# A change to a kernel

A Trainium2 kernel in raw Bass. Each change is traced through the code before it is run; then its result is given, and at the end why.

## The inputs

The reference program's inputs, by name, type and shape:

~~~text
x: float32 [4, 256, 256]
ctx_512: float32 [4, 256, 64]
mask_SxS2_bk1: bool [256, 256]
mask_BxS2_bf0: bool [4, 256]
L0_xattn_Wq: float32 [64, 64]
L0_xattn_bq: float32 [64]
L0_xattn_Wk: float32 [64, 64]
L0_xattn_bk: float32 [64]
L0_ffn_classifier_w: float32 [12, 256]
L0_ffn_e_score_correction_bias: float32 [12]
L0_ffn_gate_w: float32 [8, 128, 256]
L0_ffn_up_w: float32 [8, 128, 256]
L0_ffn_down_w: float32 [8, 256, 128]
L1_ffn_gate_w: float32 [256, 8]
L1_ffn_up_w: float32 [256, 1024]
L1_ffn_down_w: float32 [1024, 256]
L1_ffn_expert_weight: float32 [256, 256]
L1_ffn_ln_gamma: float32 [256]
L1_ffn_ln_beta: float32 [256]
L2_xattn_q_norm_w: float32 [256]
L2_xattn_k_norm_w: float32 [64]
L2_xattn_w_out: float32 [256, 256]
L2_ffn_Wgate: float32 [32, 256]
L2_ffn_Wg: float32 [32, 256, 128]
L2_ffn_Wu: float32 [32, 256, 128]
L2_ffn_Wd: float32 [32, 128, 256]
L3_ffn_gate_w: float32 [8, 256]
L3_ffn_expert_w: float32 [8, 256, 256]
L3_ffn_expert_b: float32 [8, 256]
~~~

## The kernel

This version passes the check below. Parts that the changes do not touch are left out, as marked.

~~~python
from contextlib import ExitStack
import numpy as np
import concourse.bass as bass
from concourse import mybir
F32 = mybir.dt.float32
F32R = mybir.dt.float32r
BF16 = mybir.dt.bfloat16
I32 = mybir.dt.int32
U8 = mybir.dt.uint8
U32 = mybir.dt.uint32
ALU = mybir.AluOpType
ACT = mybir.ActivationFunctionType
AX_X = mybir.AxisListType.X
P = 128
B, S, H = 4, 256, 256
TOK = B * S
TILES = TOK // P
HALF = TOK // 2
CTX = 64
# ... lines 20 to 26 stand in the diff
G_BANK, U_BANK, W_BANK, LOGIT_BANK = 4, 5, 6, 7
# ... lines 28 to 32 left out
    def __init__(self, eng, sem):
        self.eng, self.sem, self.n = eng, sem, 0
    def mark(self, ins):
        ins.then_inc(self.sem, 1)
        self.n += 1
    def join(self):
        self.eng.wait_ge(self.sem, self.n)
    def step(self, ins):
        self.mark(ins)
        self.join()
def product3(pe, out, parts, start, stop):
    ins = None
    for n, (Lh, Ll, Rh, Rl) in enumerate(parts):
        first, last = n == 0, n == len(parts) - 1
        pe.matmul(out, Lh, Rh, start=start and first, stop=False, skip_group_check=True)
        pe.matmul(out, Lh, Rl, start=False, stop=False, skip_group_check=True)
        ins = pe.matmul(out, Ll, Rh, start=False, stop=stop and last, skip_group_check=True)
    return ins
TURNS = ("f0", "a1", "f1", "a2", "o2", "f2", "a3", "f3")
def z_at(tag, n):
    return TILES * TURNS.index(tag) + n
# ... lines 54 to 60 stand in the diff
        self.R = 4 * D + 2
        self.scale = D ** -0.5
# ... lines 63 to 75 stand in the diff
        def sb(name, shape, dt=F32):
            return ctx.enter_context(nc.sbuf_tensor(name, list(shape), dt))
        sems = {}
        def sem(name):
            if name not in sems:
                sems[name] = ctx.enter_context(nc.semaphore(name))
            return sems[name]
        ps = ctx.enter_context(nc.psum_tensor("ps", [P, 8, 512], F32))
        x = sb("x", [P, TILES, H])
        z = sb("z", [P, TILES, H])
        zh = sb("zh", [P, 2, TOK], F32R)
        zl = sb("zl", [P, 2, TOK], F32R)
# ... lines 88 to 100 left out
        v16 = sb("v16", [P, TILES, 4, 32])
# ... lines 102 to 109 stand in the diff
        wl = sb("wl", [P, 2, 1024], F32R)
# ... lines 111 to 121 left out
        bias3l = sb("bias3l", [8, H], F32R)
        one = sb("one", [P, 1])
# ... lines 124 to 131 stand in the diff
        mT = sb("mT", [32, 2, 2, P], F32R)
        att = sb("att", [P, 2, 2, 16 * 9 + 8])
        attr = sb("attr", [P, 2, 16])
# ... lines 135 to 140 stand in the diff
        acc = pair_of(ef, 0, n=TOK)
        hh, hl = (pair_of(qf, at) for at in (0, 1024))
# ... lines 143 to 146 left out
        gp = sb("gp", [P, TILES, 32])
        gw = sb("gw", [P, TILES, 32])
# ... lines 149 to 152 left out
        mv = sb("mv", [P, TILES, 2])
        rstd = sb("rstd", [P, TILES])
        var = sb("var", [P, TILES])
        root = sb("root", [P, TILES])
        nmx = sb("nmx", [P, TILES])
        rsum = sb("rsum", [P, TILES])
        kst8 = nc.dram_tensor("kst8", [32, 8, TOK], F32).ap()
        kst16 = nc.dram_tensor("kst16", [64, 4, TOK], F32).ap()
        wsc = {L: nc.dram_tensor(f"wsc{L}", [ROUTED[L], 2, TOK], F32).ap() for L in (0, 2)}
        rh = [router_h[:, :, ROUTER_AT[L]:ROUTER_AT[L] + ROUTED[L]] for L in range(4)]
# ... lines 163 to 175 stand in the diff
        def b3(pair):
# ... lines 177 to 179 left out
        def _(sp):
            def load(dst, src, s):
                sp.dma_start(dst, src).then_inc(sem(s), 16)
# ... lines 183 to 185 left out
            load(cosr[:, :, :], a["cos"], "l_ctx")
            load(sinr[:, :, :], a["sin"], "l_ctx")
# ... lines 188 to 195 stand in the diff
            load(bias3[:, :], a["bias3"], "l_dense")
            load(bias0[:, :], a["bias0"].partition_broadcast(P), "l_rows")
# ... lines 198 to 209 left out
            def experts(L):
                pk = a[f"experts{L}"]
                def raw_load(pair, eb):
                    sp.dma_start(raw[:, eb, 0:WCOLS[L]], pk[2 * pair + eb, :, :]).then_inc(sem(f"f{L}_raw{eb}"), 16)
# ... lines 214 to 219 stand in the diff
                raw_load(0, 0)
                raw_load(0, 1)
                if gated:
                    sp.wait_ge(sem(f"f{L}_wlo"), 1)
                    sp.dma_start(wsc[L][:, :, :], wT[0:ROUTED[L], :, :].bitcast(F32)).then_inc(sem(f"f{L}_wsc"), 16)
# ... lines 225 to 227 left out
                with sp.Fori(1, NEXP[L] // 2) as pair:
                    for eb in (0, 1):
                        sp.wait_ge(sem(f"f{L}_split{eb}"), pair)
                        raw_load(pair, eb)
                        if gated:
# ... lines 233 to 268 stand in the diff
            attention(1)
# ... lines 270 to 273 left out
            sp.wait_ge(sem("a_st1"), grouped[3].unit0 + grouped[3].units)
# ... lines 275 to 285 left out
            sp.wait_ge(sem("stored"), 16 * TILES)
        @block.gpsimd
        def _(pool):
            c = Chain(pool, sem("pool_step"))
# ... lines 290 to 299 stand in the diff
            pool.tensor_copy(v16[:, :, :, 0:16], ctxt[:, :, :].rearrange("p t (k d) -> p t k d", d=16)
# ... lines 301 to 312 left out
            def experts(L):
# ... lines 314 to 316 left out
                    pool.wait_ge(sem("k16_stored"), 64)
                else:
                    pool.wait_ge(sem(f"f{L-1}_down"), 2 * NEXP[L - 1])
                def split(pair, eb, peeled):
# ... lines 321 to 326 left out
                    pool.tensor_tensor(wl[:, eb, 0:cols], raw[:, eb, 0:cols], wh[:, eb, 0:cols].bitcast(F32),
                                       ALU.subtract).then_inc(sem(f"f{L}_split{eb}"), 1)
                split(0, 0, True)
                split(0, 1, True)
# ... lines 331 to 339 stand in the diff
                pool.wait_ge(sem(f"f3_raw{eb}"), 16 * (pair // 2 + 1))
# ... lines 341 to 344 left out
                pool.tensor_tensor(wl[:, eb, :], raw[:, eb, :], wh[:, eb, :].bitcast(F32),
# ... lines 346 to 357 stand in the diff
                pe.wait_ge(sem("l_ctxT"), 48)
# ... lines 359 to 377 left out
                pe.wait_ge(sem("lo_ready"), bank_at(f"f{L}", 4))
# ... lines 379 to 385 left out
            def experts(L):
# ... lines 387 to 455 left out
                for i in range(4):
                    if L == 1:
                        pe.wait_ge(sem("f1_moe_read"), i + 1)
                    for t in (2 * i, 2 * i + 1):
                        for hb in (0, 1):
                            ins = pe.transpose(ps[:, 4 + i, (t % 2) * H + hb * P:(t % 2) * H + (hb + 1) * P],
                                               acc[:, hb, t * P:(t + 1) * P], ident[:, :])
# ... lines 463 to 478 stand in the diff
# ... lines 479 to 481 left out
                    if not hd.causal:
# ... lines 483 to 501 stand in the diff
                def scores(U, tt):
                    n, k = divmod(U, KJ)
                    if U >= 1:
                        pe.wait_ge(sem(f"a_e{tt}"), hd.unit0 + U)
                    bank = ST_BANK + 2 * tt
                    kt = k_of(n, k, tt * P, (tt + 1) * P)
                    if hd.causal and tt == 1:
                        pe.matmul(ps[:, bank, :], kt, q_of(n, 4 * k, 4 * k + 4, P, S), start=True, stop=False,
                                  skip_group_check=True)
                        ins = pe.matmul(ps[:, bank, :], identb[:, :], mask_k[:, :], start=False, stop=True,
                                        skip_group_check=True)
                    else:
                        for i in (0, 1):
                            ins = pe.matmul(ps[:, bank + i, :], kt, q_of(n, 4 * k + 2 * i, 4 * k + 2 * i + 2),
                                            start=True, stop=not hd.causal, skip_group_check=True)
                            if hd.causal:
                                ins = pe.matmul(ps[:, bank + i, :].rearrange("p (h s) -> p h s", s=S)[:, :, 0:P],
                                                identb[:, :], mask_k[:, 0:S], start=False, stop=True,
                                                skip_group_check=True)
                    ins.then_inc(sem(f"a_st{tt}"), 1)
                def values(U):
                    n, k = divmod(U, KJ)
                    b, j = divmod(n, 2)
                    if U >= 1:
                        pe.wait_ge(sem("a_ot"), hd.unit0 + U)
                    pe.wait_ge(sem("a_e0"), hd.unit0 + U + 1)
                    pe.wait_ge(sem("a_e1"), hd.unit0 + U + 1)
                    for tt in (0, 1):
                        vt = v[:, 2 * b + tt, j * KJ + k, :]
                        for i in (0, 1):
                            cg = 2 * tt + i
                            o = ps[32 * cg:32 * cg + 32, OT_BANK, :]
                            if hd.causal and tt == 1:
                                o = o.rearrange("p (h s) -> p h s", s=S)[:, :, P:S]
                                r = e[:, U % 2, 1, i * S:(i + 1) * S]
                            else:
                                r = e[:, U % 2, tt, i * 512:(i + 1) * 512]
                            ins = pe.matmul(o, vt, r, start=True, stop=True)
                    ins.then_inc(sem("a_pv"), 1)
                def gather(U):
                    pe.wait_ge(sem("a_ot"), hd.unit0 + U + 1)
# ... lines 543 to 545 left out
                    for st in (0, 1):
                        o = ps[:, SUM_BANK, st * 4 * d1:(st + 1) * 4 * d1].rearrange("p (i g d) -> p i g d", i=2, g=2)
                        rows = 64 if hd.causal and st == 0 else P
                        for g in (0, 1):
                            ins = pe.matmul(o[:, :, g, :], ot[0:rows, U % 2, g * S + st * P:g * S + st * P + P],
                                            sel[0:rows, :], start=st == 0 and g == 0, stop=st == 1 and g == 1,
                                            skip_group_check=True)
                    ins.then_inc(sem("a_sum"), 1)
                def turn_max(n, gathered):
                    pe.wait_ge(sem("a_max"), hd.chunk0 + (n + 1) * KJ * hd.chunks)
                    if gathered:
                        pe.wait_ge(sem("a_att"), hd.unit0 + gathered)
# ... lines 558 to 590 stand in the diff
                    for t in (2 * i, 2 * i + 1):
                        tok = slice(t * P, (t + 1) * P)
# ... lines 593 to 596 left out
            def experts3():
                for pair in range(4):
# ... lines 599 to 602 left out
                    for t in range(TILES):
# ... lines 604 to 606 left out
                        tok = slice(t * P, (t + 1) * P)
                        o = ps[:, n % 4, :]
                        pe.matmul(o, ones2[:, :], b3(pair), start=True, stop=False, skip_group_check=True)
                        parts = [(zh[:, j, tok], zl[:, j, tok], wh[:, eb, j * 512:(j + 1) * 512],
# ... lines 611 to 643 stand in the diff
                    for hf in (0, 1):
                        act.wait_ge(sem("a0_proj"), 2 * m + hf + 1)
# ... lines 646 to 657 left out
            def experts(L):
                gated = L != 1
                n_pair = NEXP[L] // 2
                def pair_units(pair, first):
                    for k in range(4):
# ... lines 663 to 668 left out
                        act.activation(sg[:, hf, :], ps[:, G_BANK if gated else G_BANK + hf, :],
# ... lines 670 to 675 stand in the diff
                        if not early:
                            act.wait_ge(sem(f"f{L}_down"), unit - 1)
                        act.copy(hh[:, hf, :], hm[:, hf, :]).then_inc(sem(f"f{L}_hh"), 1)
                if L == 0:
                    act.wait_ge(sem("k8_stored"), 64)
# ... lines 681 to 684 left out
                act.copy(acc[:, 0, :].rearrange("p (a b) -> p a b", a=2), ps[:, 0:2, :]).then_inc(sem(f"f{L}_acc"), 1)
# ... lines 686 to 692 stand in the diff
                            if sU >= 2:
                                act.wait_ge(sem("a_pv"), hd.unit0 + sU - 1)
                            if hd.causal and tt == 1:
                                dst, src = e[:, sU % 2, 1, 0:512], ps[:, ST_BANK + 2, :]
                            else:
# ... lines 698 to 724 stand in the diff
                    act.activation(ef[:, 3072:3072 + H], z[:, t, :], ACT.Square,
# ... lines 726 to 769 stand in the diff
                        i = i.rearrange("p (j h d) -> p j d h", j=2, d=D)
                    ins = dve.tensor_scalar(o, i, mv[:, t, 0:1], rstd[:, t:t + 1],
                                            ALU.subtract, ALU.mult)
                    if signal:
# ... lines 774 to 786 stand in the diff
                w = tmp.rearrange("p (b h d) -> p b h d", b=B, d=16)
# ... lines 788 to 798 left out
            def keys():
# ... lines 800 to 802 left out
                dve.tensor_tensor(lo8, ctxT[:, :], hi8.bitcast(F32), ALU.subtract).then_inc(sem("k8_split"), 1)
                dve.wait_ge(sem("l_ctx"), 64)
                sq = ef[:, 0:TILES * CTX].rearrange("p (t d) -> p t d", d=CTX)
# ... lines 806 to 812 stand in the diff
                c.step(dve.tensor_tensor(kn, kn, kw[:, :].rearrange("p (o d) -> p o d", o=1)
                                         .broadcast_to([P, TILES, CTX]), ALU.mult))
# ... lines 815 to 831 stand in the diff
                dve.tensor_tensor(lo16.rearrange("p (a b) -> p a b", a=2), ps[0:CTX, 4:6, :],
# ... lines 833 to 836 left out
                dve.wait_ge(sem("a0_z"), TILES)
# ... lines 838 to 909 left out
            def experts(L):
                gated = L != 1
                n_pair = NEXP[L] // 2
                def pair_units(pair, first):
                    for k in range(4):
# ... lines 915 to 928 left out
                        else:
                            ins = dve.tensor_tensor(hm[:, hf, :], sg[:, hf, :], ps[:, G_BANK + hf, :], ALU.mult)
# ... lines 931 to 949 left out
                    dve.wait_ge(sem("k8_stored"), 64)
# ... lines 951 to 967 left out
                for i in range(4):
                    dve.wait_ge(sem(f"f{L}_back"), i + 1)
                    o = base[:, 2 * i:2 * i + 2, :]
# ... lines 971 to 977 stand in the diff
                                                 .broadcast_to([P, TILES, H]), op))
                    c.step(dve.tensor_tensor(x[:, :, :], x[:, :, :], z[:, :, :], ALU.add))
            def attention(L):
                hd = grouped[L]
                D, KJ, HJ, d1 = hd.D, hd.KJ, hd.HJ, hd.D + 1
                def maxima(U, ch):
                    n, k = divmod(U, KJ)
                    C = U * hd.chunks + ch
                    dve.wait_ge(sem("a_rows"), hd.chunk0 + C + 1)
                    if n >= 2 and U % KJ == 0 and ch == 0:
                        dve.wait_ge(sem("a_mt"), hd.step0 + n - 1)
                    bank = ps[:, MAX_BANK + C % 2, :]
                    if hd.causal:
                        w, st = (P, 0) if ch == 0 else (S, 1)
# ... lines 992 to 998 stand in the diff
                    dve.wait_ge(sem("a_sum"), hd.unit0 + U + 1)
# ... lines 1000 to 1002 left out
                def finish(n):
                    b, j = divmod(n, 2)
                    dve.wait_ge(sem("a_att"), hd.unit0 + (n + 1) * KJ)
                    v = att[:, n % 2, :, 0:HJ * d1].rearrange("p t (h d) -> p t h d", d=d1)
                    c.step(dve.reciprocal(attr[:, :, 0:HJ], v[:, :, :, D]))
                    r = attr[:, :, 0:HJ].rearrange("p t (h o) -> p t h o", o=1).broadcast_to([P, 2, HJ, D])
                    c.step(dve.tensor_tensor(attn[:, :, :].rearrange("p t (h d) -> p t h d", d=D),
                                             v[:, :, :, 0:D], r, ALU.mult))
                    cols = slice(j * P, (j + 1) * P)
                    if hd.causal:
                        dve.tensor_copy(z[:, 2 * b:2 * b + 2, cols], attn[:, :, :]).then_inc(sem("z_ready"), 1)
                    else:
# ... lines 1015 to 1024 stand in the diff
                        dve.tensor_tensor(mT[0:2 * HJ, n % 2, 1, :], ps[0:2 * HJ, SUM_BANK, 384:512],
# ... lines 1026 to 1041 stand in the diff
                                                    ALU.mult, ALU.mult))
# ... lines 1043 to 1045 left out
                    dve.sem_inc(sem("z_ready"), 1)
# ... lines 1047 to 1053 left out
            def experts3():
                for pair in range(4):
                    for t in range(TILES):
                        n = pair * TILES + t
                        dve.wait_ge(sem("f3_y"), n + 1)
                        for i in (0, 1):
                            ins = dve.scalar_tensor_tensor(x[:, t, :], ps[:, n % 4, i * H:(i + 1) * H],
# ... lines 1061 to 1070 left out
            for m, mask in enumerate((mask_q, mask_k)):
                c.mark(dve.tensor_copy(mask[:, :].rearrange("p (g s) -> p g s", g=4),
# ... lines 1073 to 1103 stand in the diff
    i = np.arange(P)
# ... lines 1105 to 1110 left out
    turn = lambda v: np.ascontiguousarray(v.reshape(2, P, 16).transpose(1, 0, 2)).astype(np.float32)
# ... lines 1112 to 1164 left out
~~~

## The check

Each version is built for the chip and then run in the instruction-level simulator with its race detector on. The run must end, and the outputs must be finite and agree with the reference within bounds. A version can fail by a data race, a semaphore race, a deadlock, NaN or inf, wrong values, a read of memory that it has not written, or a refusal by the build. The simulator fills memory that was never written with NaN and refuses most reads of bytes that still belong to an earlier tile.

## Change 1, to the kernel above

~~~diff
--- before.py
+++ after.py
@@ -20,7 +20,7 @@
 EPS = 1e-5
 ROOT_GUESS = float(0x5F3759DF)
 MASKED = -3.0e38
-T_BANK = 2
+TURN_BANKS = {"a": ((0, 2), (6, 7)), "f": ((0, 1), (2, 3)), "o": ((0, 1), (2, 3))}
 MAX_BANK = 0
 ST_BANK = 2
 OT_BANK, SUM_BANK = 6, 7
@@ -54,7 +54,7 @@
 def bank_at(tag, n):
     return 4 * TURNS.index(tag) + n
 class Head:
-    def __init__(self, D, causal, before):
+    def __init__(self, D, causal, before, peer=None):
         self.D, self.causal = D, causal
         self.HJ = P // D
         self.KJ = self.HJ // 4
@@ -63,13 +63,20 @@
         self.steps = 2 * B
         self.units = self.steps * self.KJ
         self.chunks = 3 if causal else 4
+        self.bufs = 6 if causal else 3
+        self.tile = "c" if causal else "g"
+        self.first = peer.first + peer.steps if peer else 0
         self.step0 = before.step0 + before.steps if before else 0
         self.unit0 = before.unit0 + before.units if before else 0
         self.chunk0 = before.chunk0 + before.units * before.chunks if before else 0
     def buf(self, n):
-        return (self.step0 + n) % 3
+        return (self.first + n) % self.bufs
     def uses(self, n):
-        return (self.step0 + n) // 3 + 1
+        return (self.first + n) // self.bufs + 1
+    def q_sem(self, n):
+        return f"a_{self.tile}q{self.buf(n)}"
+    def m_sem(self, n):
+        return f"a_{self.tile}m{self.buf(n)}"
 def build(nc, a, out):
     ctx = ExitStack()
     with ctx:
@@ -102,8 +109,6 @@
         ctxT = sb("ctxT", [CTX, TOK])
         wqk = sb("wqk", [CTX, 2, CTX])
         bqk = sb("bqk", [CTX, 2])
-        m1 = sb("m1", [P, 2, S // 4], U32)
-        m2 = sb("m2", [P, B, S // 4], U32)
         mask8 = sb("mask8", [P, TILES, S], U8)
         raw = sb("raw", [P, 2, 1024])
         wh = sb("wh", [P, 2, 1024], F32R)
@@ -124,8 +129,9 @@
         ones2f = sb("ones2f", [2, P])
         ones2 = sb("ones2", [2, P], F32R)
         qs = sb("qs", [P, 3, 4096], F32R)
-        ks8 = sb("ks8", [34, 3, 4 * S], F32R)
-        ks16 = sb("ks16", [66, 3, 2 * S], F32R)
+        ks8 = sb("ks8", [P, 3, 4 * S], F32R)
+        ks16 = sb("ks16", [P, 6, 2 * S], F32R)
+        zeros = sb("zeros", [2, 1, S])
         e = sb("e", [P, 2, 2, 1024])
         ot = sb("ot", [P, 2, 512])
         mx = sb("mx", [P, 2, 32])
@@ -135,6 +141,9 @@
         attn = sb("attn", [P, 2, P])
         ef = e[:, :, :, :].rearrange("p a b c -> p (a b c)")
         qf = qs[:, :, :].rearrange("p a b -> p (a b)")
+        def stacked(hd, n, r0=0, r1=P):
+            at = hd.buf(n) * hd.HJ * S
+            return qf[r0:r1, at:at + hd.HJ * S]
         def pair_of(flat, at, rows=P, n=512):
             return flat[0:rows, at:at + 2 * n].rearrange("p (a b) -> p a b", a=2)
         sg, t1, hm = (pair_of(ef, at) for at in (0, 1024, 2048))
@@ -163,13 +172,17 @@
         rl = [router_l[:, :, ROUTER_AT[L]:ROUTER_AT[L] + ROUTED[L]] for L in range(4)]
         grouped = {1: Head(8, False, None)}
         grouped[2] = Head(16, True, grouped[1])
-        grouped[3] = Head(8, False, grouped[2])
+        grouped[3] = Head(8, False, grouped[2], grouped[1])
         NEXP = {0: 8, 1: 8, 2: 32}
         WCOLS = {0: 768, 1: 512, 2: 768}
         def units(hd):
-            return range(hd.units + hd.KJ + 3)
+            return range(hd.units + hd.KJ + 4)
+        def stages(hd, s):
+            return s, s - hd.KJ - 2, s - hd.KJ - 3, s - hd.KJ - 4
         hi8, lo8 = hh[0:CTX, :, :].rearrange("p a b -> p (a b)"), hl[0:CTX, :, :].rearrange("p a b -> p (a b)")
         hi16, lo16 = wh[0:CTX, 0, :], wl[0:CTX, 0, :]
+        m1 = gw[:, 0:4, :].rearrange("p a b -> p (a b)").rearrange("p (t s) -> p t s", t=2).bitcast(U32)
+        m2 = gp[:, :, :].rearrange("p a b -> p (a b)").rearrange("p (t s) -> p t s", t=B).bitcast(U32)
         hide = att[:, :, :, :].rearrange("p a b c -> p (a b c)")[:, 0:2 * P]
         a0q, a0k = ef[0:CTX, 2048:3072], ef[0:CTX, 3072:4096]
         a0s = ef[:, 0:2048].rearrange("p (t s) -> p t s", s=S)
@@ -188,8 +201,8 @@
             load(x[:, :, :], a["x"].rearrange("(t p) d -> p t d", p=P), "l_x")
             load(wqk[:, :, :], a["wqk"], "l_ctxT")
             load(bqk[:, :], a["bqk"], "l_ctxT")
-            load(m1[:, :, :], a["m1"].rearrange("(t p) s -> p t s", p=P), "l_mask")
-            load(m2[:, :, :], a["m2"].partition_broadcast(P), "l_mask")
+            load(m1, a["m1"].rearrange("(t p) s -> p t s", p=P), "l_mask")
+            load(m2, a["m2"].partition_broadcast(P), "l_mask")
             load(ident[:, :], a["ident"], "l_ident")
             load(router[:, :, :], a["router"], "l_dense")
             load(dense[:, :, :, :], a["dense"], "l_dense")
@@ -214,6 +227,8 @@
                 def row_load(pair, eb):
                     sp.dma_start(wrow[:, eb, :].bitcast(F32), wsc[L][2 * pair + eb, :, :]).then_inc(sem(f"f{L}_row{eb}"), 16)
                 gated = L != 1
+                if L == 0:
+                    sp.wait_ge(sem("pads"), 1)
                 if L > 0:
                     sp.wait_ge(sem(f"f{L-1}_split0"), NEXP[L - 1] // 2)
                     sp.wait_ge(sem(f"f{L-1}_split1"), NEXP[L - 1] // 2)
@@ -233,36 +248,24 @@
                             sp.wait_ge(sem(f"f{L}_spread"), pair * 4 + (2 * eb - 2))
                             row_load(pair, eb)
             def attention(L):
-                hd, ks = grouped[L], (ks16 if grouped[L].causal else ks8)
-                kst = kst16 if hd.causal else kst8
+                hd = grouped[L]
                 sp.wait_ge(sem("lo_ready"), bank_at(f"a{L}", 4))
-                if L == 1:
-                    sp.wait_ge(sem("k8_stored"), 64)
-                if L == 2:
-                    sp.wait_ge(sem("k16_stored"), 64)
-                sp.wait_ge(sem("minus_ones"), 2)
                 def step_load(n):
                     b, j = divmod(n, 2)
-                    if n >= 3:
-                        sp.wait_ge(sem("a_st1"), hd.unit0 + (n - 2) * hd.KJ)
+                    if n >= hd.bufs:
+                        sp.wait_ge(sem("a_st1"), hd.unit0 + (n - hd.bufs + 1) * hd.KJ)
                     cols = slice(b * S, b * S + S)
                     for part, src in enumerate((zh, zl, zh, zl)):
-                        sp.dma_start(qs[part * hd.D:(part + 1) * hd.D, hd.buf(n), 0:hd.HJ * S].bitcast(F32),
-                                     src[:, j, cols].bitcast(F32)).then_inc(sem(f"a_q{hd.buf(n)}"), 16)
-                    sp.dma_start(ks[0:4 * hd.D, hd.buf(n), :].rearrange("r (k t) -> r k t", t=S).bitcast(F32),
-                                 kst[:, j * hd.KJ:(j + 1) * hd.KJ, cols]).then_inc(sem(f"a_q{hd.buf(n)}"), 16)
-                step_load(0)
-                step_load(1)
-                step_load(2)
+                        sp.dma_start(stacked(hd, n, part * hd.D, (part + 1) * hd.D).bitcast(F32),
+                                     src[:, j, cols].bitcast(F32)).then_inc(sem(hd.q_sem(n)), 16)
+                for n in range(3):
+                    step_load(n)
                 for n in range(hd.steps):
                     sp.wait_ge(sem("a_mlo"), hd.step0 + n + 1)
                     for part in (0, 1):
-                        for st in (0, 1):
-                            dst = qs[4 * hd.D + part:4 * hd.D + part + 1, hd.buf(n), 0:hd.HJ * S].rearrange(
-                                "o (h s) -> o h s", s=S)[:, :, st * P:st * P + P]
-                            sp.dma_start(dst.bitcast(F32),
-                                         mT[st * hd.HJ:(st + 1) * hd.HJ, n % 2, part, :].bitcast(F32)
-                                         ).then_inc(sem(f"a_m{hd.buf(n)}"), 16)
+                        row = 4 * hd.D + part
+                        sp.dma_start(stacked(hd, n, row, row + 1).bitcast(F32),
+                                     mT[0:2 * hd.HJ, n % 2, part, :].bitcast(F32)).then_inc(sem(hd.m_sem(n)), 16)
                     if 1 <= n < hd.steps - 2:
                         step_load(n + 2)
             experts(0)
@@ -290,10 +293,16 @@
             c.mark(pool.memset(one[:, :], 1.0))
             c.mark(pool.memset(v8[:, :, :, :], 0.0))
             c.mark(pool.memset(v16[:, :, :, :], 0.0))
+            c.mark(pool.memset(ks8[:, :, :].bitcast(F32), 0.0))
+            c.mark(pool.memset(ks16[:, :, :].bitcast(F32), 0.0))
+            c.mark(pool.memset(zeros[:, :, :], 0.0))
             c.join()
             c.mark(pool.memset(v8[:, :, :, 8:9], 1.0))
             c.mark(pool.memset(v16[:, :, :, 16:17], 1.0))
+            c.mark(pool.memset(ks8[32:34, :, :].bitcast(F32), -1.0))
+            c.mark(pool.memset(ks16[64:66, :, :].bitcast(F32), -1.0))
             c.join()
+            pool.memset(qf[:, 2048:12288].bitcast(F32), 0.0).then_inc(sem("pads"), 1)
             pool.wait_ge(sem("l_ctx"), 64)
             pool.tensor_copy(v8[:, :, :, 0:8], ctxt[:, :, :].rearrange("p t (k d) -> p t k d", d=8)
                              ).then_inc(sem("v_ready"), 1)
@@ -331,9 +340,28 @@
                 with pool.Fori(1, n_pair) as pair:
                     split(pair, 0, False)
                     split(pair, 1, False)
+            def attention(L):
+                hd, ks = grouped[L], (ks16 if grouped[L].causal else ks8)
+                kst = kst16 if hd.causal else kst8
+                pool.wait_ge(sem("lo_ready"), bank_at(f"a{L}", 4))
+                if L == 1:
+                    pool.wait_ge(sem("k8_stored"), 64)
+                if L == 2:
+                    pool.wait_ge(sem("k16_stored"), 64)
+                for n in range(hd.steps):
+                    b, j = divmod(n, 2)
+                    if n >= hd.bufs:
+                        pool.wait_ge(sem("a_st1"), hd.unit0 + (n - hd.bufs + 1) * hd.KJ)
+                    pool.dma_start(ks[0:4 * hd.D, hd.buf(n), :].rearrange("r (k t) -> r k t", t=S).bitcast(F32),
+                                   kst[:, j * hd.KJ:(j + 1) * hd.KJ, b * S:b * S + S]).then_inc(sem(hd.q_sem(n)), 16)
+                    pool.dma_start(stacked(hd, n, 4 * hd.D, 4 * hd.D + 2).rearrange("r (h s) -> r h s", s=S).bitcast(F32),
+                                   zeros[:, :, :].broadcast_to([2, hd.HJ, S])).then_inc(sem(hd.q_sem(n)), 16)
             experts(0)
+            attention(1)
             experts(1)
+            attention(2)
             experts(2)
+            attention(3)
             pool.wait_ge(sem("f2_down"), 2 * NEXP[2])
             for pair in range(4):
                 eb = pair % 2
@@ -346,12 +374,11 @@
                                    ALU.subtract).then_inc(sem(f"f3_split{eb}"), 1)
         @block.tensor
         def _(pe):
-            def turn(tag):
-                for u in range(4):
-                    hf, j = divmod(u, 2)
-                    pe.wait_ge(sem("z_ready"), z_at(tag, 4 * hf + 4))
+            def turn(tag, hf):
+                pe.wait_ge(sem("z_ready"), z_at(tag, 4 * hf + 4))
+                for j in (0, 1):
                     for q in range(4):
-                        ins = pe.transpose(ps[:, T_BANK + u, q * P:(q + 1) * P],
+                        ins = pe.transpose(ps[:, TURN_BANKS[tag[0]][hf][j], q * P:(q + 1) * P],
                                            z[:, hf * 4 + q, j * P:(j + 1) * P], ident[:, :])
                     ins.then_inc(sem("turned"), 1)
             def attention0():
@@ -463,16 +490,16 @@
                     ins.then_inc(sem(f"f{L}_back"), 1)
             def attention(L):
                 hd, ks = grouped[L], (ks16 if grouped[L].causal else ks8)
-                D, KJ, R = hd.D, hd.KJ, hd.R
+                D, KJ = hd.D, hd.KJ
                 v = v16 if hd.causal else v8
                 sel = sel16 if hd.causal else sel8
                 if L == 1:
                     pe.wait_ge(sem("l_att"), 48)
                     pe.wait_ge(sem("v_ready"), 2)
-                def q_of(n, h0, h1, s0=0, s1=S, rows=R):
-                    return qs[0:rows, hd.buf(n), 0:hd.HJ * S].rearrange("r (h s) -> r h s", s=S)[:, h0:h1, s0:s1]
-                def k_of(n, k, t0, t1, rows=R):
-                    return ks[0:rows, hd.buf(n), k * S + t0:k * S + t1]
+                def q_of(n, h0, h1, s0=0, s1=S):
+                    return stacked(hd, n).rearrange("r (h s) -> r h s", s=S)[:, h0:h1, s0:s1]
+                def k_of(n, k, t0, t1):
+                    return ks[:, hd.buf(n), k * S + t0:k * S + t1]
                 def max_chunk(U, c):
                     n, k = divmod(U, KJ)
                     C = U * hd.chunks + c
@@ -483,19 +510,19 @@
                         st, hp = divmod(c, 2)
                         for i in (0, 1):
                             h = 4 * k + 2 * hp + i
-                            ins = pe.matmul(out[:, i * S:(i + 1) * S], q_of(n, h, h + 1, st * P, st * P + P, 4 * D),
-                                            k_of(n, k, 0, S, 4 * D), start=i == 0, stop=i == 1, skip_group_check=True)
+                            ins = pe.matmul(out[:, i * S:(i + 1) * S], q_of(n, h, h + 1, st * P, st * P + P),
+                                            k_of(n, k, 0, S), start=i == 0, stop=i == 1, skip_group_check=True)
                     elif c == 0:
                         for i in range(4):
                             h = 4 * k + i
-                            pe.matmul(out[:, i * P:(i + 1) * P], q_of(n, h, h + 1, 0, P, 4 * D),
-                                      k_of(n, k, 0, P, 4 * D), start=i == 0, stop=False, skip_group_check=True)
+                            pe.matmul(out[:, i * P:(i + 1) * P], q_of(n, h, h + 1, 0, P),
+                                      k_of(n, k, 0, P), start=i == 0, stop=False, skip_group_check=True)
                         ins = pe.matmul(out, identb[:, :], mask_q[:, :], start=False, stop=True, skip_group_check=True)
                     else:
                         for i in (0, 1):
                             h = 4 * k + 2 * (c - 1) + i
-                            pe.matmul(out[:, i * S:(i + 1) * S], q_of(n, h, h + 1, P, S, 4 * D),
-                                      k_of(n, k, 0, S, 4 * D), start=i == 0, stop=False, skip_group_check=True)
+                            pe.matmul(out[:, i * S:(i + 1) * S], q_of(n, h, h + 1, P, S),
+                                      k_of(n, k, 0, S), start=i == 0, stop=False, skip_group_check=True)
                         ins = pe.matmul(out.rearrange("p (h t) -> p h t", t=S)[:, :, P:S], identb[:, :],
                                         mask_q[:, 0:S], start=False, stop=True, skip_group_check=True)
                     ins.then_inc(sem("a_rows"), 1)
@@ -558,33 +585,30 @@
                     pe.transpose(ps[0:2 * hd.HJ, SUM_BANK, 384:512],
                                  mx[:, n % 2, 0:2 * hd.HJ], ident[:, :]).then_inc(sem("a_mt"), 1)
                 for s in units(hd):
-                    mU, sU, vU, gU = s, s - KJ - 1, s - KJ - 2, s - KJ - 3
-                    step_begins = mU % KJ == 0 and mU < hd.units
-                    if step_begins:
-                        n = mU // KJ
-                        pe.wait_ge(sem(f"a_q{hd.buf(n)}"), 80 * hd.uses(n))
+                    mU, sU, vU, gU = stages(hd, s)
                     if mU < hd.units:
+                        if mU % KJ == 0:
+                            pe.wait_ge(sem(hd.q_sem(mU // KJ)), 96 * hd.uses(mU // KJ))
                         max_chunk(mU, 0)
+                    if mU % KJ == 0 and 0 < mU <= hd.units:
+                        turn_max(mU // KJ - 1, max(0, gU))
                     if 0 <= sU < hd.units:
                         if sU % KJ == 0:
-                            n = sU // KJ
-                            pe.wait_ge(sem(f"a_m{hd.buf(n)}"), 64 * hd.uses(n))
+                            pe.wait_ge(sem(hd.m_sem(sU // KJ)), 32 * hd.uses(sU // KJ))
                         scores(sU, 0)
                     if mU < hd.units:
                         max_chunk(mU, 1)
-                    if mU % KJ == 0 and 0 < mU <= hd.units:
-                        turn_max(mU // KJ - 1, max(0, gU))
-                    if 0 <= vU < hd.units:
-                        values(vU)
+                    if 0 <= sU < hd.units:
+                        scores(sU, 1)
                     if mU < hd.units:
                         max_chunk(mU, 2)
-                    if 0 <= sU < hd.units:
-                        scores(sU, 1)
                     if 0 <= gU < hd.units:
                         pe.wait_ge(sem("a_mlo"), hd.step0 + min(mU // KJ, hd.steps))
                         gather(gU)
                     if mU < hd.units and hd.chunks == 4:
                         max_chunk(mU, 3)
+                    if 0 <= vU < hd.units:
+                        values(vU)
             def project():
                 pe.wait_ge(sem("lo_ready"), bank_at("o2", 4))
                 for i in range(4):
@@ -611,33 +635,41 @@
                                   wl[:, eb, j * 512:(j + 1) * 512]) for j in (0, 1)]
                         product3(pe, o, parts, False, True).then_inc(sem("f3_y"), 1)
             attention0()
-            turn("f0")
+            turn("f0", 0)
+            turn("f0", 1)
             logits(0)
             experts(0)
-            turn("a1")
+            turn("a1", 0)
+            turn("a1", 1)
             attention(1)
-            turn("f1")
+            turn("f1", 0)
+            turn("f1", 1)
             logits(1)
             experts(1)
-            turn("a2")
+            turn("a2", 0)
+            turn("a2", 1)
             attention(2)
-            turn("o2")
+            turn("o2", 0)
+            turn("o2", 1)
             project()
-            turn("f2")
+            turn("f2", 0)
+            turn("f2", 1)
             logits(2)
             experts(2)
-            turn("a3")
+            turn("a3", 0)
+            turn("a3", 1)
             attention(3)
-            turn("f3")
+            turn("f3", 0)
+            turn("f3", 1)
             logits(3)
             experts3()
         @block.scalar
         def _(act):
-            def split_hi(tag):
-                for u in range(4):
-                    hf, j = divmod(u, 2)
-                    act.wait_ge(sem("turned"), bank_at(tag, u + 1))
-                    act.copy(zh[:, j, hf * HALF:(hf + 1) * HALF], ps[:, T_BANK + u, :]).then_inc(sem("hi_ready"), 1)
+            def split_hi(tag, hf):
+                for j in (0, 1):
+                    act.wait_ge(sem("turned"), bank_at(tag, 2 * hf + j + 1))
+                    act.copy(zh[:, j, hf * HALF:(hf + 1) * HALF], ps[:, TURN_BANKS[tag[0]][hf][j], :]
+                             ).then_inc(sem("hi_ready"), 1)
             def attention0():
                 act.wait_ge(sem("l_ctxT"), 48)
                 for m, dst in ((0, a0q), (1, a0k)):
@@ -670,6 +702,8 @@
                                        ACT.Silu if gated else ACT.Relu).then_inc(sem(f"f{L}_act"), 1)
                         if gated and first and k == 0:
                             act.wait_ge(sem(f"f{L}_wturned"), 1)
+                            if L == 0:
+                                act.wait_ge(sem("pads"), 1)
                             act.copy(wT[0:ROUTED[L], 0, :].rearrange("e (a b) -> e a b", a=2),
                                      ps[0:ROUTED[L], W_BANK:W_BANK + 2, :]).then_inc(sem(f"f{L}_whi"), 1)
                         act.wait_ge(sem(f"f{L}_hm"), unit + 1)
@@ -686,7 +720,14 @@
             def attention(L):
                 hd = grouped[L]
                 for s in units(hd):
-                    mU, sU, vU = s, s - hd.KJ - 1, s - hd.KJ - 2
+                    mU, sU, vU, _ = stages(hd, s)
+                    if mU % hd.KJ == 0 and 0 < mU <= hd.units:
+                        n = mU // hd.KJ - 1
+                        act.wait_ge(sem("a_mt"), hd.step0 + n + 1)
+                        if n >= 2:
+                            act.wait_ge(sem(hd.m_sem(n - 2)), 32 * hd.uses(n - 2))
+                        act.copy(mT[0:2 * hd.HJ, n % 2, 0, :], ps[0:2 * hd.HJ, SUM_BANK, 384:512]
+                                 ).then_inc(sem("a_mhi"), 1)
                     for tt in (0, 1):
                         if 0 <= sU < hd.units:
                             act.wait_ge(sem(f"a_st{tt}"), hd.unit0 + sU + 1)
@@ -698,27 +739,18 @@
                                 dst = e[:, sU % 2, tt, :].rearrange("p (a b) -> p a b", a=2)
                                 src = ps[:, ST_BANK + 2 * tt:ST_BANK + 2 * tt + 2, :]
                             act.activation(dst, src, ACT.Exp, scale=hd.scale).then_inc(sem(f"a_e{tt}"), 1)
-                        if tt:
-                            continue
-                        if mU % hd.KJ == 0 and 0 < mU <= hd.units:
-                            n = mU // hd.KJ - 1
-                            act.wait_ge(sem("a_mt"), hd.step0 + n + 1)
-                            if n >= 2:
-                                act.wait_ge(sem(f"a_m{hd.buf(n - 2)}"), 64 * hd.uses(n - 2))
-                            act.copy(mT[0:2 * hd.HJ, n % 2, 0, :], ps[0:2 * hd.HJ, SUM_BANK, 384:512]
-                                     ).then_inc(sem("a_mhi"), 1)
-                        if 0 <= vU < hd.units:
-                            act.wait_ge(sem("a_pv"), hd.unit0 + vU + 1)
-                            if vU >= 2:
-                                act.wait_ge(sem("a_sum"), hd.unit0 + vU - 1)
-                            if hd.causal:
-                                act.copy(ot[0:64, vU % 2, :], ps[0:64, OT_BANK, :])
-                                cut = "p (h s) -> p h s"
-                                act.copy(ot[64:P, vU % 2, :].rearrange(cut, s=S)[:, :, P:S],
-                                         ps[64:P, OT_BANK, :].rearrange(cut, s=S)[:, :, P:S]
-                                         ).then_inc(sem("a_ot"), 1)
-                            else:
-                                act.copy(ot[:, vU % 2, :], ps[:, OT_BANK, :]).then_inc(sem("a_ot"), 1)
+                    if 0 <= vU < hd.units:
+                        act.wait_ge(sem("a_pv"), hd.unit0 + vU + 1)
+                        if vU >= 2:
+                            act.wait_ge(sem("a_sum"), hd.unit0 + vU - 1)
+                        if hd.causal:
+                            act.copy(ot[0:64, vU % 2, :], ps[0:64, OT_BANK, :])
+                            cut = "p (h s) -> p h s"
+                            act.copy(ot[64:P, vU % 2, :].rearrange(cut, s=S)[:, :, P:S],
+                                     ps[64:P, OT_BANK, :].rearrange(cut, s=S)[:, :, P:S]
+                                     ).then_inc(sem("a_ot"), 1)
+                        else:
+                            act.copy(ot[:, vU % 2, :], ps[:, OT_BANK, :]).then_inc(sem("a_ot"), 1)
             def squares():
                 act.wait_ge(sem("a2_q"), 8)
                 for t in range(TILES):
@@ -726,44 +758,53 @@
                                    accum_out=rsum[:, t:t + 1]).then_inc(sem("a2_sq"), 1)
                     act.wait_ge(sem("a2_sq"), t + 1)
             attention0()
-            split_hi("f0")
+            split_hi("f0", 0)
+            split_hi("f0", 1)
             gate(0)
             experts(0)
-            split_hi("a1")
+            split_hi("a1", 0)
+            split_hi("a1", 1)
             attention(1)
-            split_hi("f1")
+            split_hi("f1", 0)
+            split_hi("f1", 1)
             experts(1)
             squares()
-            split_hi("a2")
+            split_hi("a2", 0)
+            split_hi("a2", 1)
             attention(2)
-            split_hi("o2")
-            split_hi("f2")
+            split_hi("o2", 0)
+            split_hi("o2", 1)
+            split_hi("f2", 0)
+            split_hi("f2", 1)
             gate(2)
             experts(2)
-            split_hi("a3")
+            split_hi("a3", 0)
+            split_hi("a3", 1)
             attention(3)
-            split_hi("f3")
+            split_hi("f3", 0)
+            split_hi("f3", 1)
             gate(3)
         @block.vector
         def _(dve):
             c = Chain(dve, sem("dve_step"))
-            def inverse_root(v, scale):
-                c.step(dve.tensor_scalar(var[:, :], v, scale, EPS, ALU.mult, ALU.add))
-                c.step(dve.tensor_scalar(rstd[:, :].bitcast(I32), var[:, :].bitcast(I32), -0.5, ROOT_GUESS,
-                                         ALU.mult, ALU.add))
+            def inverse_root(v, scale, t0, t1):
+                y, w, r = rstd[:, t0:t1], var[:, t0:t1], root[:, t0:t1]
+                c.step(dve.tensor_scalar(w, v, scale, EPS, ALU.mult, ALU.add))
+                c.step(dve.tensor_scalar(y.bitcast(I32), w.bitcast(I32), -0.5, ROOT_GUESS, ALU.mult, ALU.add))
                 for _ in range(3):
-                    c.step(dve.tensor_tensor(root[:, :], rstd[:, :], rstd[:, :], ALU.mult))
-                    c.step(dve.scalar_tensor_tensor(root[:, :], root[:, :], -0.5, var[:, :], ALU.mult, ALU.mult))
-                    c.step(dve.scalar_tensor_tensor(rstd[:, :], root[:, :], 1.5, rstd[:, :], ALU.add, ALU.mult))
-            def normalise(src, dst, signal=None, D=None):
-                for t in range(TILES):
+                    c.step(dve.tensor_tensor(r, y, y, ALU.mult))
+                    c.step(dve.scalar_tensor_tensor(r, r, -0.5, w, ALU.mult, ALU.mult))
+                    c.step(dve.scalar_tensor_tensor(y, r, 1.5, y, ALU.add, ALU.mult))
+            def normalise(src, dst, hf, signal=None, D=None):
+                tiles = range(4 * hf, 4 * hf + 4)
+                for t in tiles:
                     c.mark(dve.bn_stats(bst[:, t, :], src[:, t, :]))
                 c.join()
-                for t in range(TILES):
+                for t in tiles:
                     c.mark(dve.bn_aggr(mv[:, t, :], bst[:, t, :]))
                 c.join()
-                inverse_root(mv[:, :, 1], 1.0)
-                for t in range(TILES):
+                inverse_root(mv[:, 4 * hf:4 * hf + 4, 1], 1.0, 4 * hf, 4 * hf + 4)
+                for t in tiles:
                     o, i = dst[:, t, :], src[:, t, :]
                     if D:
                         o = o.rearrange("p (j d h) -> p j d h", j=2, d=D)
@@ -774,13 +815,12 @@
                         ins.then_inc(sem(signal), 1)
                     else:
                         c.mark(ins)
-            def split_lo(tag):
-                for u in range(4):
-                    hf, j = divmod(u, 2)
+            def split_lo(tag, hf):
+                for j in (0, 1):
                     tok = slice(hf * HALF, (hf + 1) * HALF)
-                    dve.wait_ge(sem("hi_ready"), bank_at(tag, u + 1))
-                    dve.tensor_tensor(zl[:, j, tok], ps[:, T_BANK + u, :], zh[:, j, tok].bitcast(F32),
-                                      ALU.subtract).then_inc(sem("lo_ready"), 1)
+                    dve.wait_ge(sem("hi_ready"), bank_at(tag, 2 * hf + j + 1))
+                    dve.tensor_tensor(zl[:, j, tok], ps[:, TURN_BANKS[tag[0]][hf][j], :],
+                                      zh[:, j, tok].bitcast(F32), ALU.subtract).then_inc(sem("lo_ready"), 1)
             def rotate(src, dst, tmp, J, heads):
                 q = src.rearrange("p (b t) (j h d) -> p b t j h d", t=2, j=J, d=16)
                 o = dst.rearrange("p (b t) (j d h) -> p b t j h d", t=2, j=J, d=16)
@@ -806,7 +846,7 @@
                 kn = ef[:, 1024:1024 + TILES * CTX].rearrange("p (t d) -> p t d", d=CTX)
                 c.step(dve.tensor_tensor(sq, ctxt[:, :, :], ctxt[:, :, :], ALU.mult))
                 c.step(dve.tensor_reduce(rsum[:, :], sq, AX_X, ALU.add))
-                inverse_root(rsum[:, :], 1.0 / CTX)
+                inverse_root(rsum[:, :], 1.0 / CTX, 0, TILES)
                 c.step(dve.tensor_tensor(kn, ctxt[:, :, :],
                                          rstd[:, :].rearrange("p (t o) -> p t o", o=1).broadcast_to([P, TILES, CTX]),
                                          ALU.mult))
@@ -815,17 +855,16 @@
                 rotate(kn, kr[:, :, :], ef[:, 512:768], 1, 4)
                 dve.tensor_copy(kn[:, 0:1, 0:1], kr[:, 0:1, 0:1]).then_inc(sem("kr_ready"), 1)
             def attention0():
-                dve.memset(ks8[32:34, :, :].bitcast(F32), -1.0).then_inc(sem("minus_ones"), 1)
-                dve.memset(ks16[64:66, :, :].bitcast(F32), -1.0).then_inc(sem("minus_ones"), 1)
                 dve.memset(ones2f[:, :], 1.0).then_inc(sem("ones_f"), 1)
                 dve.wait_ge(sem("ones_f"), 1)
                 dve.tensor_copy(ones2[:, :], ones2f[:, :]).then_inc(sem("ones_ready"), 1)
                 keys()
                 dve.wait_ge(sem("l_x"), 16)
-                normalise(x, z, "a0_z")
+                normalise(x, z, 0, "a0_z")
+                normalise(x, z, 1, "a0_z")
                 dve.wait_ge(sem("l_mask"), 32)
                 for b in range(B):
-                    ins = dve.tensor_tensor(mask8[:, 2 * b:2 * b + 2, :], m1[:, :, :].bitcast(U8),
+                    ins = dve.tensor_tensor(mask8[:, 2 * b:2 * b + 2, :], m1.bitcast(U8),
                                             m2[:, b:b + 1, :].bitcast(U8).broadcast_to([P, 2, S]), ALU.max)
                     c.mark(ins)
                 dve.wait_ge(sem("k16_split"), 1)
@@ -971,7 +1010,8 @@
                     c.mark(dve.tensor_tensor(o, ps[:, 4 + i, :].rearrange("p (t d) -> p t d", d=H), o, ALU.add))
                 c.join()
                 if L == 1:
-                    normalise(z, z)
+                    normalise(z, z, 0)
+                    normalise(z, z, 1)
                     c.join()
                     for row, op in ((gamma, ALU.mult), (beta, ALU.add)):
                         c.step(dve.tensor_tensor(z[:, :, :], z[:, :, :], row[:, :].rearrange("p (o d) -> p o d", o=1)
@@ -992,7 +1032,8 @@
                         h0 = 4 * k + (0 if ch == 0 else 2 * (ch - 1))
                     else:
                         w, st, h0 = S, ch // 2, 4 * k + 2 * (ch % 2)
-                    dve.tensor_reduce(mx[:, n % 2, st * HJ + h0:st * HJ + h0 + 512 // w], bank.rearrange("p (h t) -> p h t", t=w),
+                    columns = mx[:, n % 2, 0:2 * HJ].rearrange("p (h st) -> p h st", st=2)
+                    dve.tensor_reduce(columns[:, h0:h0 + 512 // w, st], bank.rearrange("p (h t) -> p h t", t=w),
                                       AX_X, ALU.max).then_inc(sem("a_max"), 1)
                 def collect(U):
                     n, k = divmod(U, KJ)
@@ -1015,10 +1056,9 @@
                         c.step(dve.tensor_tensor(x[:, 2 * b:2 * b + 2, cols], x[:, 2 * b:2 * b + 2, cols],
                                                  attn[:, :, :], ALU.add))
                 for s in units(hd):
-                    mU, gU = s, s - KJ - 3
+                    mU, _, _, gU = stages(hd, s)
                     if mU < hd.units:
                         maxima(mU, 0)
-                        maxima(mU, 1)
                     if mU % KJ == 0 and 0 < mU <= hd.units:
                         n = mU // KJ - 1
                         dve.wait_ge(sem("a_mhi"), hd.step0 + n + 1)
@@ -1026,16 +1066,19 @@
                                           mT[0:2 * HJ, n % 2, 0, :].bitcast(F32), ALU.subtract
                                           ).then_inc(sem("a_mlo"), 1)
                     if mU < hd.units:
-                        for ch in range(2, hd.chunks):
-                            maxima(mU, ch)
+                        maxima(mU, 1)
+                        maxima(mU, 2)
                     if 0 <= gU < hd.units:
                         collect(gU)
-                        if gU % KJ == KJ - 1:
-                            finish(gU // KJ)
+                    if mU < hd.units and hd.chunks == 4:
+                        maxima(mU, 3)
+                    if 0 <= gU < hd.units and gU % KJ == KJ - 1:
+                        finish(gU // KJ)
             def queries():
-                normalise(x, z, "a2_q")
+                normalise(x, z, 0, "a2_q")
+                normalise(x, z, 1, "a2_q")
                 dve.wait_ge(sem("a2_sq"), TILES)
-                inverse_root(rsum[:, :], 1.0 / H)
+                inverse_root(rsum[:, :], 1.0 / H, 0, TILES)
                 qn = ef[:, 0:2048].rearrange("p (t d) -> p t d", d=H)
                 for t in range(TILES):
                     c.mark(dve.scalar_tensor_tensor(qn[:, t, :], z[:, t, :], rstd[:, t:t + 1], qw[:, :],
@@ -1073,31 +1116,45 @@
                                        hide[:, m * P:(m + 1) * P].rearrange("p (o s) -> p o s", o=1)
                                        .broadcast_to([P, 4, P])))
             c.join()
-            normalise(x, z, "z_ready")
-            split_lo("f0")
+            normalise(x, z, 0, "z_ready")
+            normalise(x, z, 1, "z_ready")
+            split_lo("f0", 0)
+            split_lo("f0", 1)
             gate(0)
             experts(0)
-            normalise(x, z, "z_ready", 8)
-            split_lo("a1")
+            normalise(x, z, 0, "z_ready", 8)
+            normalise(x, z, 1, "z_ready", 8)
+            split_lo("a1", 0)
+            split_lo("a1", 1)
             attention(1)
-            normalise(x, z, "z_ready")
-            split_lo("f1")
+            normalise(x, z, 0, "z_ready")
+            normalise(x, z, 1, "z_ready")
+            split_lo("f1", 0)
+            split_lo("f1", 1)
             gate(1)
             experts(1)
             queries()
-            split_lo("a2")
+            split_lo("a2", 0)
+            split_lo("a2", 1)
             attention(2)
-            split_lo("o2")
+            split_lo("o2", 0)
+            split_lo("o2", 1)
             project()
-            normalise(x, z, "z_ready")
-            split_lo("f2")
+            normalise(x, z, 0, "z_ready")
+            normalise(x, z, 1, "z_ready")
+            split_lo("f2", 0)
+            split_lo("f2", 1)
             gate(2)
             experts(2)
-            normalise(x, z, "z_ready", 8)
-            split_lo("a3")
+            normalise(x, z, 0, "z_ready", 8)
+            normalise(x, z, 1, "z_ready", 8)
+            split_lo("a3", 0)
+            split_lo("a3", 1)
             attention(3)
-            normalise(x, z, "z_ready")
-            split_lo("f3")
+            normalise(x, z, 0, "z_ready")
+            normalise(x, z, 1, "z_ready")
+            split_lo("f3", 0)
+            split_lo("f3", 1)
             gate(3)
             experts3()
 def constants():
~~~

### Trace

1. Hunks, in order.
- `T_BANK` becomes `TURN_BANKS`: "a" turns use banks 0, 2, 6, 7; "f" and "o" turns use 0 to 3.
- `Head` gains `bufs` (6 causal, 3 otherwise), `first`, and semaphores `a_gq*`, `a_cq*`, `a_gm*`, `a_cm*`.
- `m1`, `m2` become views of `gw`, `gp`.
- `ks8` becomes [128, 3, 1024], `ks16` [128, 6, 512]; new `zeros`.
- `stacked` addresses `qf` at `buf * HJ * S`; `stages` is one step deeper.
- SP: waits `pads`, loses the key load and the `minus_ones` wait; two max-row DMAs per step instead of four.
- Pool: memsets of `ks8`, `ks16`, `zeros`, `qf[:, 2048:12288]`; new `attention` with two DMAs per step.
- PE: `turn` per half, score operands over 128 rows, loop reordered, waits 96 and 32.
- ACT, DVE: split by half, loops reordered, `mx` columns interleaved as (h st).

2. Space. `ks8` stays 12 KiB per partition. `ks16` grows from 6144 to 12288 bytes, `zeros` adds 1024, `m1` and `m2` free 512 + 1024. Net growth is 5632 bytes; the total cannot be formed from the printed lines. For the causal head HJ = 8, so 6 × 2048 = 12288 columns fit `qf` exactly.

3. Semaphore counts. Per step SP adds 4 × 16 and Pool 2 × 16, giving 96. Layer 1, n = 0, 3, 6: buffer 0, waits 96, 192, 288. Layer 3 has `first` = 8: n = 0 is buffer 2, `uses` = 3; layer 1 filled buffer 2 at n = 2, 5, so 288 is right. Layer 2: n = 6 is buffer 0, wait 192. Both issuers guard reloads with `a_st1 >= unit0 + (n - bufs + 1) * KJ`. `m_sem` gets 2 × 16 per step against `32 * hd.uses`. The counts agree.

4. Rows 0 to 127 in the score matmuls: who writes rows past 4D + 2? `ks8`, `ks16` are zeroed in full, then rows 32:34 and 64:66 get -1 after `c.join()`. In `qf`, the memset covers only `qf[:, 2048:12288]`. Columns 0:2048 are `hh, hl = (pair_of(qf, at) for at in (0, 1024))`, written on all 128 rows by `act.copy(hh[:, hf, :], hm[:, hf, :])` during experts(0); the `hl` writer is left out. Finite stale values meet zero key rows. Rows 4D and 4D + 1 are zeroed per step by the `zeros` DMA before the max pass, under the 96 wait. No NaN follows from the printed lines.

5. Does the `pads` memset overlap other users? `hi8`, `lo8` lie below column 2048. SP waits `pads` before experts(0), ACT waits it before its `wT` copy; the `wT` definition is left out. Those two waits cover that alias.

6. Max-row layout. `mx` column 2h + st turns into `mT` row 2h + st, 128 values each; the destination row is (h, s) with s = st·128 + p, flat offset (2h + st)·128 + p. The orders match.

7. `m1`, `m2` aliases. `gw[:, 0:4, :]` is 128 words = 2 × 64; `gp` is 256 words = 4 × 64. DVE reads them after `dve.wait_ge(sem("l_mask"), 32)`, ahead of `gate(0)`, whose lines are left out.

8. Turn banks at "f0" (0 to 3), "a1" (0, 2, 6, 7) and the following ones. Every turn waits `z_ready`; except for "f0", "o2" and "f2", DVE raises it after its earlier reads of those banks, and DVE's normalise follows the `back` or `a_att` chain that follows ACT's reads. For "o2", half 0 waits `z_at("o2", 4)`, that is four increments. In causal `finish(n)`: `dve.tensor_copy(z[...], attn).then_inc(sem("z_ready"), 1)`, one per step, so the wait is met by finish(3), in mid-attention. PE issues `turn("o2", 0)` after all of attention(2), so the question is whether attention's last readers of banks 0 and 1 have ended.

9. Last readers of banks 0, 1 in layer 2 (KJ = 2, units = 16). They are DVE `maxima` for chunks C = 46, 47. `turn_max(7)` at mU = 16 holds PE on `a_max >= chunk0 + 8 * 2 * 3` = chunk0 + 48, all chunks. Banks 0 and 1 are therefore free. Half 1 writes banks 2, 3 after `z_at("o2", 8)`; the last Exp reads are closed already by `values(15)` waiting `a_e0`, `a_e1`. The writes to `zh` by `split_hi("o2", 0)` follow SP's last loads, since PE waited the 96 count of step 7. Closed.

10. SUM_BANK in the new PE order, layer 1 (KJ = 4), s = 12: gU = 4, `turn_max(2, 4)` waits `a_att >= unit0 + 4`, so collect(0..3) are done; gather(3) was issued at s = 11 and gather(4) comes later in s = 12, behind `a_mlo >= step0 + 3`, which follows both readers of columns 384:512. On DVE collect(3) stands in s = 11, before the `a_mhi` wait of s = 12. No cycle, no bank overlap.

11. Deadlock check on max chunks, s = 4. PE: chunk 0, then `turn_max(0)` needs 16 chunks, all from s ≤ 3 on DVE. ACT copies `mT`, DVE does `maxima(4, 0)`, the subtraction, then chunks 1, 2. The `max_chunk` wait is left out. scores(0) at s = 6 needs the SP DMAs behind `a_mlo >= 1`. SP's `step_load(3)` after n = 1 waits `a_st1 >= 4` (s = 9), which needs only the max rows of step 0; PE needs step 3 at s = 12, and step 2's max rows come after `a_mlo >= 3` at s = 12. Progress holds. For the causal head at s = 4: `turn_max(1)`, then scores(0) needs step 0 rows, sent since s = 2.

12. `e` and `ot` reuse. In step s, ACT writes `e[sU % 2]` after `a_pv >= sU - 1`, i.e. values(sU − 2), issued at s − 1. `values(vU)` waits `a_ot >= vU` and both Exps of vU from s − 1. gather(gU) waits `a_ot >= gU + 1`, ACT's copy at the end of s − 1. ACT's copy of `ot[vU % 2]` waits gather(vU − 2) from s − 1. All edges point backwards.

13. Pool's new writes at layer starts. They wait `lo_ready >= bank_at(aL, 4)`, after the previous experts' use of `hh`, `hl` and the previous attention's scores. The zero rows and SP's max rows hit the same bytes; the latter wait `a_mlo`, behind PE's 96 wait. Pool's experts(1) splits come after its attention(1) queue, which, behind its `lo_ready` and `k8_stored` waits, needs only `a_st1`. The removed `minus_ones` wait is replaced by `c.join()` on Pool ahead of the key DMAs.

14. Legality. `ks8`, `ks16`, `qs` are F32R matmul operands now filled by Pool memsets through `.bitcast(F32)`; DMAs keep F32 on both sides, so no cast. The `zeros` source has a zero step in a non-leading dimension; the Trainium skill's DMA page (DMA: Bandwidth & Descriptors) allows a repeating source. Memset starts are partitions 0, 32, 64.

15. Semaphore ownership. Each `q_sem` was raised only by SP DMAs; now SP (HWDGE) and Pool (SWDGE) DMAs both increment it while in flight. The same DMA page asks for a dedicated semaphore that is 0 at first DMA use. At n = 0 both queues start behind the same `lo_ready` wait, so Pool's first DMA may find `a_gq0` already raised by SP. Whether the builder or simulator rejects a semaphore shared by both descriptor paths, the Trainium skill does not say. Only the full 96 is awaited, and the next round cannot begin before `a_st1`, so the wait has one meaning.

16. Weighing. No printed line yields a certain race, cycle or unwritten read. The riskiest new access is the 128-row read of `stacked(...)`, closed by the `pads` memset, the `hh`/`hl` writes and `pe.wait_ge(sem(hd.q_sem(mU // KJ)), 96 * hd.uses(mU // KJ))`. Remaining risks are the mixed-queue semaphore, the 5632 extra bytes, and left-out lines. The forecast is a pass, with refusal or a semaphore complaint as the main alternatives.

Verdict before the run: it passes the check (chance of passing: 52 in 100).

### Result

The version failed with a data race.

~~~text
RaceCondition: Serialization hazard (Pool instruction with Q7 core 2 writing SBUF partitions 32-47 then Pool instruction with Q7 core 0 writing SBUF partitions 32-47): the earlier instruction is Pool instruction #12 and engine Pool is only synchronized with Pool instructions through #10 when the current instruction issues; two Q7 cores both reading, or both writing, the same 16 SBUF partitions at the same time can corrupt data and hang the Pool engine (seen on trn2 hardware). Make the Pool engine wait for the earlier instruction's completion before it issues the current one.
Earlier instruction:
I-426 :  PL Memset out=[dt.float32@v16_set+16:[[1024, 128], [32, 32]]] mode=Const constant=1065353216  update:S[pool_step]++1
Current instruction:
I-427 :  PL Memset out=[dt.float32@ks8_set+98304:[[3072, 2], [1, 3072]]] mode=Const constant=3212836864  update:S[pool_step]++1
~~~

## Trying a fix

The earlier instruction, #12, is the 1.0 memset `v16[:, :, :, 16:17]` over 128 partitions; its Q7 core 2 writes partitions 32-47. The current one is the -1.0 memset `ks8[32:34, :, :]`, new in the change: offset 98304 is 32 × 3072. Cores are counted from an operand's start partition, so here core 0 writes that group. The last `c.join()` covers Pool only through #10; queue order does not hold core 0 back. `ks16[64:66, :, :]` has the same slip against v16's core 4. The repair must complete the full-height memsets before either shifted one. One `c.join()` after the `v16` ones memset serves both. The two -1.0 memsets both run on core 0, and the existing second join covers them before the full-height `qf` memset.

~~~diff
--- before.py
+++ after.py
@@ -300,4 +300,5 @@
             c.mark(pool.memset(v8[:, :, :, 8:9], 1.0))
             c.mark(pool.memset(v16[:, :, :, 16:17], 1.0))
+            c.join()
             c.mark(pool.memset(ks8[32:34, :, :].bitcast(F32), -1.0))
             c.mark(pool.memset(ks16[64:66, :, :].bitcast(F32), -1.0))
~~~

The new join waits for every marked Pool memset, so core 0 cannot overlap cores 2 or 4 on the shifted rows. It adds no increment, keeps all later counts and takes no space; its wait depends only on earlier Pool work, so it adds no cycle. The first fault may have hidden another: `q_sem` is raised from SP and Pool queues, and some `qf` aliases are left out. A pass is more likely than not. Chance of passing: 69 in 100.

The patched version stopped with an error in the simulator.

~~~text
RuntimeError: Attempt to update semaphore #123 a_gq0 in software dma but it must start at 0 and instead its value is 16
~~~

### A second try, on top of the first

The first try's cause is cured: the run passes the Q7 memsets, and a second fault of the change shows. The new message names `a_gq0`, semaphore #123: a software DMA wants it at 0 at its first use and finds 16. SP raises it by 16 for each of four `stacked` loads, while Pool, released by the same `lo_ready` wait, adds its key and `zeros` DMAs through the same `hd.q_sem(n)`. One SP load landing first explains the 16. Step 15 weighed this sharing without deciding it. The repair must give Pool's DMAs semaphores of their own, one per buffer: a new `k_sem` takes 2 × 16 per step, `q_sem` keeps 4 × 16, and PE waits for both. Causal `a_cq*` has the same slip and goes through the same lines.

~~~diff
--- before.py
+++ after.py
@@ -76,4 +76,6 @@
     def q_sem(self, n):
         return f"a_{self.tile}q{self.buf(n)}"
+    def k_sem(self, n):
+        return f"a_{self.tile}k{self.buf(n)}"
     def m_sem(self, n):
         return f"a_{self.tile}m{self.buf(n)}"
@@ -355,7 +357,7 @@
                         pool.wait_ge(sem("a_st1"), hd.unit0 + (n - hd.bufs + 1) * hd.KJ)
                     pool.dma_start(ks[0:4 * hd.D, hd.buf(n), :].rearrange("r (k t) -> r k t", t=S).bitcast(F32),
-                                   kst[:, j * hd.KJ:(j + 1) * hd.KJ, b * S:b * S + S]).then_inc(sem(hd.q_sem(n)), 16)
+                                   kst[:, j * hd.KJ:(j + 1) * hd.KJ, b * S:b * S + S]).then_inc(sem(hd.k_sem(n)), 16)
                     pool.dma_start(stacked(hd, n, 4 * hd.D, 4 * hd.D + 2).rearrange("r (h s) -> r h s", s=S).bitcast(F32),
-                                   zeros[:, :, :].broadcast_to([2, hd.HJ, S])).then_inc(sem(hd.q_sem(n)), 16)
+                                   zeros[:, :, :].broadcast_to([2, hd.HJ, S])).then_inc(sem(hd.k_sem(n)), 16)
             experts(0)
             attention(1)
@@ -590,5 +592,6 @@
                     if mU < hd.units:
                         if mU % KJ == 0:
-                            pe.wait_ge(sem(hd.q_sem(mU // KJ)), 96 * hd.uses(mU // KJ))
+                            pe.wait_ge(sem(hd.q_sem(mU // KJ)), 64 * hd.uses(mU // KJ))
+                            pe.wait_ge(sem(hd.k_sem(mU // KJ)), 32 * hd.uses(mU // KJ))
                         max_chunk(mU, 0)
                     if mU % KJ == 0 and 0 < mU <= hd.units:
~~~

Pool alone now raises `a_gk*` and `a_ck*`, so each stands at 0 at its first software DMA. The counts 64 and 32 sum to the old 96, and `a_st1` still guards every reload. Nine more semaphores are needed, and the left-out lines hide how many are free. Attention itself has not yet run under the simulator, so a later fault may still show; a pass remains likelier. Chance of passing: 71 in 100.

The patched version passed the check.

The runs confirm both repairs together; the join alone only got past the first fault, and the patched version was not run on a chip. The patch cures both and keeps the change, giving up only overlap between the ones and `-1.0` memsets. No run tested `ks16` or `a_ck*` alone. "`a_st1` still guards every reload" is false: layer 3's first three steps have `n < hd.bufs` and rest on `lo_ready`.

## Why change 1 failed

Two Q7 cores must not both read, or both write, the same 16 partitions at once, even in different tensors. The rule comes from the check, which reports corruption and hangs on trn2. The Trainium skill's "GPSIMD Engine Reference" agrees that consecutive Pool instructions are no barrier between cores. Before the change the `-1.0` memsets ran on DVE, and their Pool neighbours `v8` and `v16` start at partition 0.

The second fault has its own rule: a semaphore that a software DMA raises must be 0 at its first such use, as the DMA page that step 15 cites also asks. Before the change SP issued the query and key loads alike, so no Pool DMA shared their semaphore.

The trace in hindsight. Step 4 checked the order of the `-1.0` memsets only against the zero fill of the same bytes. Step 14 noted "Memset starts are partitions 0, 32, 64" and treated that as a matter of legality alone. No step compared the moved memsets with their Pool neighbours, although `mark` contains no wait.

Step 15 came close to the second fault: it cited the rule and saw that Pool's first DMA "may find `a_gq0` already raised by SP". It then fell back on "the wait has one meaning", which concerns the awaited total and not the starting value.

Step 16's "No printed line yields a certain race" is therefore false, and it named the wrong riskiest access, though it did list the mixed-queue semaphore among the remaining risks. Step 5's "Those two waits cover that alias" was unsupported, because it rested on a definition the step itself called left out. The byte sums of step 2 and the semaphore totals of step 3 recount correctly.

To carry over. When a compute instruction is added to or moved onto Pool, check for a completion wait between it and each neighbouring Pool compute instruction that starts at another partition, wherever both read, or both write, the same 16 partitions, even in different tensors. When a DMA moves onto Pool, see that its semaphore is still 0 at its first software DMA; a semaphore that nothing else raises ensures this.
